# A change to a kernel

A Trainium2 kernel in raw Bass. Each change is traced through the code before it is run; then its result is given, and at the end why.

## The inputs

From the reference program:

~~~python
kernel_name = 'mk_xattn_seq_d2_seqx_r4_f3f353'
~~~

The reference program's inputs, by name, type and shape:

~~~text
x: float32 [8, 100, 512]
ctx_2048: float32 [8, 361, 512]
L0_xattn_w_q: float32 [512, 512]
L0_xattn_w_k: float32 [512, 512]
L0_xattn_w_v: float32 [512, 512]
L0_xattn_w_o: float32 [512, 512]
L0_xattn_alpha: float32 []
L1_xattn_ln1_scale: float32 [512]
L1_xattn_ln1_offset: float32 [512]
L1_xattn_wq1: float32 [512, 2048]
L1_xattn_bq1: float32 [2048]
L1_xattn_wk1: float32 [512, 2048]
L1_xattn_bk1: float32 [2048]
L1_xattn_wv1: float32 [512, 2048]
L1_xattn_bv1: float32 [2048]
L1_xattn_wo1: float32 [2048, 512]
L1_xattn_bo1: float32 [512]
L1_xattn_bias_k1: float32 [1, 1, 16, 128]
L1_xattn_bias_v1: float32 [1, 1, 16, 128]
L1_xattn_ln2_scale: float32 [512]
L1_xattn_ln2_offset: float32 [512]
L1_xattn_wq2: float32 [512, 2048]
L1_xattn_bq2: float32 [2048]
L1_xattn_wk2: float32 [512, 2048]
L1_xattn_bk2: float32 [2048]
L1_xattn_wv2: float32 [512, 2048]
L1_xattn_bv2: float32 [2048]
L1_xattn_wo2: float32 [2048, 512]
L1_xattn_bo2: float32 [512]
L1_xattn_bias_k2: float32 [1, 1, 16, 128]
L1_xattn_bias_v2: float32 [1, 1, 16, 128]
L1_xattn_ln_mlp_scale: float32 [512]
L1_xattn_ln_mlp_offset: float32 [512]
L1_xattn_w_fc1: float32 [512, 2048]
L1_xattn_b_fc1: float32 [2048]
L1_xattn_w_fc2: float32 [2048, 512]
L1_xattn_b_fc2: float32 [512]
~~~

## The kernel

This version passes the check below. Parts that the changes do not touch are left out, as marked.

~~~python
from contextlib import ExitStack
import numpy as np
import concourse.bass as bass
from concourse import mybir
F32 = mybir.dt.float32
F32R = mybir.dt.float32r
ACT = mybir.ActivationFunctionType
ALU = mybir.AluOpType
AX_X = mybir.AxisListType.X
P = 128
B, L, D = 8, 100, 512
S = 361
T = S + 1
H = 16
# ... lines 15 to 17 left out
NB = B // HALVES
N = NB * L
NQ = N // 2
CH = 121
CHUNKS = [(0, CH), (CH, CH), (2 * CH, T - 2 * CH)]
LAYERS = 2
# ... lines 24 to 26 left out
FULL_SCALE = float(D) ** -0.5
BQ, BK, BV, BIAS_K = range(4)
SCALE_COL, OFFSET_COL, RES_COL = range(3)
BLK = 125
SLOTS = 5
RING = SLOTS * L
BLOCKS = [(j * BLK, min(BLK, H * L - j * BLK)) for j in range(-(-H * L // BLK))]
# ... lines 34 to 56 left out
ORDER = [piece for place in PLACES for piece in pieces(place)]
# ... lines 58 to 61 left out
W_LAYER = len(ORDER)
# ... lines 63 to 84 left out
    order, before = products("start"), []
    for k, b in STEPS:
        order += products((k, b, "a")) + products((k, b, "m")) + before + products((k, b, "b"))
        before = attended(k, b)
# ... lines 89 to 92 left out
UNIT_OF = [next(k for k, unit in enumerate(UNITS) if sum(BLOCKS[unit[-1]]) >= (h + 1) * L) for h in range(H)]
def build(nc, xT_d, ctxT_d, ctx_d, l0w_d, alpha_d, head_w_d, cols_d, rows_d, norm_d, mlp_w_d, mlp_b_d, out_d):
# ... lines 95 to 97 left out
    with ExitStack() as ctx:
# ... lines 99 to 110 left out
        stats = sb("stats", [P, 2, 4])
# ... lines 112 to 120 left out
        c_hi = sb("ctxT_hi", [P, DC, NB * T], F32R)
        r_hi = sb("ctx_rows_hi", [P, NB * 3, D], F32R)
        with ExitStack() as loaded:
            c_in = sb("ctxT_in", [P, DC, NB * T], F32, loaded)
            r_in = sb("ctx_rows_in", [P, NB * 3, D], F32, loaded)
        c_lo = sb("ctxT_lo", [P, DC, NB * T], F32R)
        r_lo = sb("ctx_rows_lo", [P, NB * 3, D], F32R)
# ... lines 128 to 133 left out
        with ExitStack() as single:
# ... lines 135 to 137 left out
            with ExitStack() as batches:
                x1 = sb("x1", [P, DC, N], F32, batches)
                x1_hi, x1_lo = split("x1", [P, DC, N], batches)
                p0_hi, p0_lo = split("p0", [P, 2, 3, L], batches)
                u_rows = sb("u_rows", [P, 2, D], F32, batches)
                prob0 = sb("prob0", [P, 2, T], F32, batches)
# ... lines 144 to 172 left out
        prob = sb("prob", [P, 2, T])
# ... lines 174 to 178 left out
            key_stage = sb("key_stage", [P, KEYS, D], F32, before_layers)
        w_hi, w_lo = zip(*[split(f"wbuf{j}", [P, D]) for j in range(WBUFS)])
        stage = [sb(f"stage{j}", [P, D]) for j in range(STAGES)]
        w0 = sb("w0", [P, DC, LAYERS * H])
        psum = ctx.enter_context(nc.psum_tensor("psum", [P, 8, 512], F32))
        bank = [psum[:, j, :] for j in range(8)]
        S_BANK, PT_BANK, M_BANK = 0, 2, 3
        def sems(names):
            return [sem(n) for n in names.split()]
        const_ready, const0, rows_clear = sems("const_ready const0 rows_clear")
        alpha_ld, cols_ld, mlp_b_ld = sems("alpha_ld cols_ld mlp_b_ld")
        x_ld = [sem(f"x_ld{j}") for j in range(2)]
        xn_ld = sem("xn_ld")
        ct_ld = [sem(f"ct_ld{b}") for b in range(NB)]
        cr_ld = [sem(f"cr_ld{b}") for b in range(NB)]
        l0w_ld = [sem(f"l0w_ld{j}") for j in range(2 * DC)]
# ... lines 195 to 201 stand in the diff
        kb_ld = [sem(f"kb_ld{j}") for j in range(KEYS)]
        norm_ld, n_mean, n_cen, n_sq, n_var, n_sd, n_rstd, n_scaled, n_hi, n_lo = sems(
            "norm_ld n_mean n_cen n_sq n_var n_sd n_rstd n_scaled n_hi n_lo")
        stage_ld = [sem(f"stage_ld{j}") for j in range(STAGES)]
        w_hi_s, stage_free = sems("w_hi_s stage_free")
        s0_mm, s0_row, s0_out, s0_ld = sems("s0_mm s0_row s0_out s0_ld")
        dv_hi_s, dv_lo_s, dv_out = sems("dv_hi_s dv_lo_s dv_out")
        dv_ld = [sem(f"dv_ld{j}") for j in range(2)]
        y_mm, y_hi, y_done = sems("y_mm y_hi y_done")
        s_mm, s_col, s_max, s_exp, s_rcp, s_norm = sems("s_mm s_col s_max s_exp s_rcp s_norm")
        pt_mm, pt_hi, pt_lo, pb_hi, pb_lo, u_mm, u_hi, u_lo = sems("pt_mm pt_hi pt_lo pb_hi pb_lo u_mm u_hi u_lo")
        mstage_ld = [sem(f"mstage_ld{j}") for j in range(4)]
        w1_hi_s, w2_hi_s, w1_ready, w2_ready = sems("w1_hi_s w2_hi_s w1_ready w2_ready")
        g_mm, g_gelu, g_hi_s, g_lo_s, m_mm, m_add = sems("g_mm g_gelu g_hi_s g_lo_s m_mm m_add")
        landed = sem("landed")
        def wait(eng, s, count):
            if count > 0:
                eng.wait_ge(s, count)
# ... lines 220 to 225 left out
        def batch(b):
            return slice(b * L, (b + 1) * L)
        def slot(h):
            return slice(h % SLOTS * L, (h % SLOTS + 1) * L)
        def columns(ap):
            return ap.rearrange("p (b q) -> p b q", q=L)
# ... lines 232 to 245 left out
        def later_out(j, turn, m):
            n = (0, DC, 2 * DC)[j + turn] + m
            return n, bank[1 + n % 3][:, 0:N]
# ... lines 249 to 251 left out
        def mean_of(j, n):
            return bank[5 + n if j == BETWEEN else n][:, 0:NQ]
        def var_of(j, n):
            return bank[5 + n][:, NQ:N] if j == BETWEEN else bank[2 + n][:, 0:NQ]
        def made_bank(kind, n):
            return bank[M_BANK + (M_AT[kind, n] + 2) % MBUFS]
# ... lines 258 to 261 left out
        def mlp_out(m):
            return bank[(2, 3, 4, 7)[m]][:, 0:N]
        block = ctx.enter_context(nc.Block())
        @block.sync
        def _(sp):
            def load_ctx_columns(use, b):
                sp.dma_start(c_in[:, :, b * T:(b + 1) * T], ctxT_d[use % TURNS * NB + b]).then_inc(ct_ld[b], 16)
# ... lines 269 to 273 left out
            def load_key_weights(i):
                wait(sp, kw_s, i - KEYS + 1)
                sp.dma_start(kb[:, i % KEYS, :], diff_d[i].partition_broadcast(P)).then_inc(kb_ld[i % KEYS], 16)
                sp.dma_start(key_stage[:, i % KEYS, :], head_w_d[i * 4 + KINDS.index("q")]).then_inc(kb_ld[i % KEYS], 16)
            def load_weights(ph, i):
                kind, h = ORDER[i]
                wait(sp, stage_free, ph * W_LAYER + i - STAGES + 1)
                load_stage(ph * W_LAYER + i, head_w_d[((ph % LAYERS) * H + h) * 4 + KINDS.index(kind)])
            keys = iter(range(LAYERS * H))
            def some_key_weights(count):
                for _ in range(count):
                    load_key_weights(next(keys))
# ... lines 286 to 288 left out
            load_ctx_columns(0, 0)
            sp.wait_ge(diff_s, 1)
            sp.dma_start(diff_d, diff[:, 0, :]).then_inc(diff_out, 16)
            sp.dma_start(cols[:, :, :], cols_d).then_inc(cols_ld, 16)
            sp.dma_start(norm_p[:, :, :, :], norm_d.rearrange("l p c k -> p l c k")).then_inc(norm_ld, 16)
            load_ctx_rows(0, 0)
            load_ctx_columns(0, 1)
            load_ctx_rows(0, 1)
            load_ctx_columns(0, 2)
            load_ctx_rows(0, 2)
            load_ctx_columns(0, 3)
            sp.wait_ge(lw_mm, DC)
            sp.dma_start(x1[:, :, :], xT_d[1]).then_inc(x_ld[1], 16)
            load_ctx_rows(0, 3)
            sp.dma_start(alpha_col[:, :], alpha_d.partition_broadcast(P)).then_inc(alpha_ld, 16)
            sp.dma_start(mlp_b[:, :], mlp_b_d).then_inc(mlp_b_ld, 16)
            sp.wait_ge(dv_lo_s, 1)
            sp.dma_start(dv_d[0].rearrange("(h k) -> h k", k=P), dv_hi[:, :].bitcast(F32)).then_inc(dv_out, 16)
# ... lines 307 to 324 stand in the diff
                    sp.wait_ge(y_mm, ph * R_LAYER + R_AT["v", 2 * pair - 3] + 1)
                elif ph > 0:
                    sp.wait_ge(y_mm, ph * R_LAYER)
                else:
                    sp.wait_ge(rows_clear, 2)
                    sp.wait_ge(dv_out, 32)
                at = ((ph % LAYERS) * H + 2 * pair) * P
                for row, part in ((0, 0), (32, 0), (64, 1)):
                    sp.dma_start(dv3[row:row + 1, pair % 2, :].bitcast(F32), dv_d[part:part + 1, at:at + 2 * P])\
                      .then_inc(dv_ld[pair % 2], 16)
            for half in range(HALVES):
                for l in range(LAYERS):
                    ph = half * LAYERS + l
                    early = WBUFS + STAGES
                    if ph == 0:
                        for i in range(2, early):
                            load_weights(ph, i)
                    sp.wait_ge(s0_row, ph + 1)
                    wait(sp, s_col, ph * S_LAYER)
# ... lines 344 to 351 left out
                    for i in range(early, W_LAYER):
                        load_weights(ph, i)
                        if ORDER[i][0] == "v" and ORDER[i][1] % 2 == 0:
                            load_bias_rows(ph, ORDER[i][1] // 2)
                    if l + 1 < LAYERS:
                        for i in range(early):
                            load_weights(ph + 1, i)
                for fb in range(FB):
# ... lines 360 to 370 left out
                    if half + 1 < HALVES and 4 <= fb < 4 + 2 * NB:
                        (load_ctx_columns, load_ctx_rows)[fb % 2](TURNS, (fb - 4) // 2)
                if half + 1 < HALVES:
                    for i in range(early):
                        load_weights(ph + 1, i)
# ... lines 376 to 380 left out
        def _(pool):
            def copy(out, in_):
                return nc.gpsimd.tensor_tensor(out, in_, zero_col[0:in_.shape[0], :].broadcast_to(tuple(in_.shape)), ALU.add)
# ... lines 384 to 388 left out
            def ctx_rows_lo(use, b):
                at = slice(3 * b, 3 * b + 3)
                pool.wait_ge(cr_hi_s, use * NB + b + 1)
                nc.gpsimd.tensor_tensor(r_lo[0:CH, at, :], r_in[0:CH, at, :], r_hi[0:CH, at, :].bitcast(F32),
                                        ALU.subtract).then_inc(cr_lo_s, 1)
            def key_diff():
# ... lines 395 to 398 left out
                copy(dv_hi[:, :], diff[:, 1, :]).then_inc(dv_hi_s, 1)
# ... lines 400 to 405 left out
                nc.gpsimd.tensor_tensor(k_dot[:, :], k_dot[:, :], cols[:, BQ, :], ALU.mult).then_inc(kdot_done, 1)
            def key_weights(i):
# ... lines 408 to 411 left out
                wait(pool, kw_sum, i - len(kw) + 1)
                nc.gpsimd.tensor_tensor(kw[i % len(kw)][:, :, :], key_stage[:, i % KEYS, :].rearrange("p (c k) -> p c k", k=P),
                                        kb[:, i % KEYS, :].unsqueeze(1).broadcast_to((P, DC, P)), ALU.mult).then_inc(kw_s, 1)
            def split_weights(ph, i):
                use = ph * W_LAYER + i
                held = stage[use % STAGES][:, :]
                hi, lo = w_hi[i % WBUFS][:, :], w_lo[i % WBUFS][:, :]
                pool.wait_ge(stage_ld[use % STAGES], use // STAGES * 16 + 16)
                if i >= WBUFS:
                    user = ORDER[i - WBUFS]
                    pool.wait_ge(y_mm, ph * R_LAYER + R_AT[user] + OUTPUTS[user[0]])
                elif ph > 0:
                    user = ORDER[W_LAYER - WBUFS + i]
                    pool.wait_ge(y_mm, (ph - 1) * R_LAYER + R_AT[user] + OUTPUTS[user[0]])
                copy(hi, held).then_inc(w_hi_s, 1)
                pool.wait_ge(w_hi_s, ph * W_LAYER + i + 1)
                nc.gpsimd.tensor_tensor(lo, held, hi.bitcast(F32), ALU.subtract).then_inc(stage_free, 1)
            keys = iter(range(LAYERS * H))
            def some_key_weights(count):
                for _ in range(count):
                    key_weights(next(keys))
            key_diff()
# ... lines 434 to 462 stand in the diff
                            nc.gpsimd.memset(pb3[:, :, :].bitcast(F32), 0.0).then_inc(rows_clear, 1)
                        split_weights(ph, i)
                pool.wait_ge(y_mm, ph * R_LAYER + R_AT["v", H - 1] + 1)
                def w1_low(k):
                    pool.wait_ge(w1_hi_s, half * FB + k + 1)
                    nc.gpsimd.tensor_tensor(w1_lo[:, k % 2, :], mlp_stage[k % 4][:, 0, :],
                                            w1_hi[:, k % 2, :].bitcast(F32), ALU.subtract).then_inc(w1_ready, 1)
                def w2_low(k):
                    pool.wait_ge(w2_hi_s, half * FB + k + 1)
                    nc.gpsimd.tensor_tensor(w2_lo[:, k % 2, :], mlp_stage[k % 4][:, 1, :],
                                            w2_hi[:, k % 2, :].bitcast(F32), ALU.subtract).then_inc(w2_ready, 1)
                again = half + 1 < HALVES
                w1_low(0)
                w2_low(0)
                w1_low(1)
                for fb in range(FB):
# ... lines 479 to 482 left out
                    if again and fb in CTX_ROWS_AT:
                        ctx_rows_lo(TURNS, CTX_ROWS_AT.index(fb))
        @block.tensor
        def _(pe):
# ... lines 487 to 503 left out
            def key_bias():
                pe.wait_ge(kdot_done, 1)
                pe.wait_ge(lu_copied, TURNS * NB)
                for l in range(LAYERS):
                    mm = pe.matmul(bank[7][0:H, l:l + 1], k_dot[:, l * H:(l + 1) * H], mean_w[:, 0:1])
                mm.then_inc(b0_mm, 1)
            def single_head():
                def weights(j, c):
                    pe.wait_ge(l0w_ld[j * DC + c], 32)
                    for g in range(DC):
                        mm = pe.matmul(bank[j * DC + g], chunk(l0w[2 * j][:, c, :], g), l0w[2 * j + 1][:, c, :],
# ... lines 515 to 517 left out
                def queries0():
                    pe.wait_ge(x_lo_s, 1)
                    pe.wait_ge(lw_lo, DC)
                    for m in range(DC):
                        product(bank[m][:, 0:N], lambda c: chunk(qk_hi[:, c, :], m), lambda c: chunk(qk_lo[:, c, :], m),
                                lambda c: h_hi[:, c, :], lambda c: h_lo[:, c, :]).then_inc(lq_mm, 1)
                def queries1(m):
                    n, out = later_out(0, 0, m)
                    pe.wait_ge(x_lo_s, 2)
                    wait(pe, lr_done, n - 2)
                    product(out, lambda c: chunk(qk_hi[:, c, :], m), lambda c: chunk(qk_lo[:, c, :], m),
                            lambda c: x1_hi[:, c, :], lambda c: x1_lo[:, c, :]).then_inc(lr_mm, 1)
                def outputs(turn, m):
                    n, out = later_out(1, turn, m)
                    u_hi, u_lo = attended(turn)
                    pe.wait_ge(lu_lo, turn * NB + NB)
                    pe.wait_ge(lr_done, n - 2)
                    product(out, lambda c: chunk(vo_hi[:, c, :], m), lambda c: chunk(vo_lo[:, c, :], m),
                            lambda c: u_hi[:, c, :], lambda c: u_lo[:, c, :]).then_inc(lr_mm, 1)
                def scores0(g):
                    turn, b = divmod(g, NB)
                    pe.wait_ge(ct_lo_s, g + 1)
                    if turn == 1:
                        pe.wait_ge(lr_done, DC)
                    wait(pe, ls_exp, g - 1)
                    if g < 2:
                        pe.wait_ge(lw_lo, DC + g + 1)
                    ctx_b = slice(b * T, (b + 1) * T)
# ... lines 546 to 552 stand in the diff
                    for t, (t0, rows) in enumerate(CHUNKS):
                        mm = pe.transpose(bank[6][0:rows, t * L:(t + 1) * L], prob0[0:L, g % 2, t0:t0 + rows], ident[0:L, 0:L])
                    mm.then_inc(lp_mm, 1)
                def attend0(g):
                    b = g % NB
                    pe.wait_ge(lp_lo, g + 1)
                    pe.wait_ge(cr_lo_s, g + 1)
                    if g == 0:
                        pe.wait_ge(lw_lo, 2 * DC)
                    wait(pe, lu_copied, g)
                    for t, (_, rows) in enumerate(CHUNKS):
                        mm = mm3(bank[7][0:L, :], p0_hi[0:rows, g % 2, t, :], p0_lo[0:rows, g % 2, t, :],
                                 r_hi[0:rows, 3 * b + t, :], r_lo[0:rows, 3 * b + t, :], start=(t == 0), stop=(t == 2))
                    mm.then_inc(lu_mm, 1)
                def turned(g):
                    pe.wait_ge(lu_copied, g + 1)
                    wait(pe, lu_lo, g)
                    for m in range(DC):
                        mm = pe.transpose(bank[0][:, m * L:(m + 1) * L], chunk(u_rows[0:L, g % 2, :], m), ident[0:L, 0:L])
# ... lines 572 to 600 left out
                turned(3)
                scores0(5)
                outputs(0, 0)
                turn_probs0(4)
                outputs(0, 1)
                attend0(4)
                turn_probs0(5)
                scores0(6)
                turned(4)
                attend0(5)
                scores0(7)
                turned(5)
                turn_probs0(6)
                outputs(0, 2)
                attend0(6)
                turn_probs0(7)
                turned(6)
# ... lines 618 to 623 stand in the diff
            def mean_sums(j, x, added):
                for c in range(DC):
                    added(c)
                    for n in range(2):
                        mm = pe.matmul(mean_of(j, n), mean_w[:, :], x[:, c, piece(n)], start=(c == 0), stop=(c == DC - 1))
                        if c == DC - 1:
                            mm.then_inc(n_mean, 1)
            def keep_busy(count):
                for _ in range(count):
                    pe.matmul(bank[4][:, 0:P], mean_w[:, :], mean_w[:, :], start=True, stop=True)
            def square_sums(j):
                if j == BETWEEN:
                    pe.wait_ge(n_cen, n_chunks(j, 1, DC - 1))
                else:
                    keep_busy(BUSY_AT_CENTRE)
                for n in range(2):
                    for c in range(DC):
# ... lines 641 to 643 left out
            def layer(half, l):
                ph = half * LAYERS + l
                j = norm_at(half, l)
                if j != BETWEEN:
# ... lines 648 to 652 left out
                    keep_busy(BUSY_AT_ROOTS)
# ... lines 654 to 664 left out
                def weights(kind, h):
                    i = W_AT[kind, h]
                    pe.wait_ge(stage_free, ph * W_LAYER + i + 1)
                    return w_hi[i % WBUFS], w_lo[i % WBUFS]
                def bias_scores(n):
# ... lines 670 to 674 left out
                    product_of_norm(bank[PT_BANK][0:H, piece(n)], lambda c: w0_hi[:, c, first],
# ... lines 676 to 715 left out
                def scores(k, b, x):
                    i = S_AT[k, b, x]
                    f0, rows = BLOCKS[UNITS[k][x]]
                    last_head = (f0 + rows - 1) // L
                    pe.wait_ge(y_done, ph * R_LAYER + R_AT["k", last_head] + DC)
                    wait(pe, s_exp, ph * S_LAYER + i - 1)
                    ctx_b = slice(b * T, (b + 1) * T)
                    product(bank[S_BANK + i % 2][0:rows, 0:T], lambda c: a_hi[:, c, b, ring(f0, rows)],
                            lambda c: a_lo[:, c, b, ring(f0, rows)], lambda c: c_hi[:, c, ctx_b],
                            lambda c: c_lo[:, c, ctx_b]).then_inc(s_mm, 1)
                def turn_probs(k, b, x):
# ... lines 727 to 732 left out
                    wait(pe, pt_lo, turn)
                    for t, (t0, t_rows) in enumerate(CHUNKS):
                        mm = pe.transpose(bank[PT_BANK][0:t_rows, t * PT_STEP:t * PT_STEP + rows],
# ... lines 736 to 800 left out
            def mlp_block(half):
# ... lines 802 to 809 left out
                else:
                    keep_busy(BUSY_AT_ROOTS)
                def first_hidden(fb, n):
                    pe.wait_ge(w1_ready, half * FB + fb + 1)
                    done = product_of_norm(bank[fb % 2][:, piece(n)], lambda c: chunk(w1_hi[:, fb % 2, :], c),
# ... lines 815 to 817 left out
                def hidden(fb):
                    pe.wait_ge(w1_ready, half * FB + fb + 1)
                    pe.wait_ge(g_lo_s, half * FB + fb - 1)
                    product(bank[fb % 2][:, 0:N], lambda c: chunk(w1_hi[:, fb % 2, :], c),
# ... lines 822 to 844 left out
        def _(act):
            def copy(out, in_):
                return nc.scalar.activation(out, in_, ACT.Copy)
            def ctx_columns_hi(use, b):
                ctx_b = slice(b * T, (b + 1) * T)
                act.wait_ge(ct_ld[b], use * 16 + 16)
                copy(c_hi[:, :, ctx_b], c_in[:, :, ctx_b]).then_inc(ct_hi_s, 1)
            def ctx_rows_hi(use, b):
                at = slice(3 * b, 3 * b + 3)
                act.wait_ge(cr_ld[b], use * 16 + 16)
                copy(r_hi[0:CH, at, :], r_in[0:CH, at, :]).then_inc(cr_hi_s, 1)
            def single_head():
# ... lines 857 to 860 left out
                def weights_hi(j):
                    for g in range(j * DC, j * DC + DC):
                        act.wait_ge(lw_mm, g + 1)
                        copy((qk_hi, vo_hi)[j][:, g % DC, :], bank[g]).then_inc(lw_hi, 1)
                def queries0_hi(m):
                    act.wait_ge(lq_mm, m + 1)
                    copy(q2_hi[:, m, :], bank[m][:, 0:N]).then_inc(lq_hi, 1)
                def queries1_hi(m):
                    n, out = later_out(0, 0, m)
                    act.wait_ge(lr_mm, n + 1)
                    copy(q2_hi[:, m, :], out).then_inc(lr_hi, 1)
                def exp0(g):
                    act.wait_ge(ls_neg, g + 1)
                    wait(act, lp_mm, g - 1)
                    st = stats[0:L, g % 2, :]
                    nc.scalar.activation(prob0[0:L, g % 2, 1:T], bank[4 + g % 2][0:L, 1:T], ACT.Exp, bias=st[:, 1:2],
                                         scale=FULL_SCALE, accum_out=st[:, 2:3]).then_inc(ls_exp, 1)
                def probs0_hi(g):
                    act.wait_ge(lp_mm, g + 1)
                    wait(act, lu_mm, g - 1)
# ... lines 881 to 888 stand in the diff
                        .then_inc(lu_hi, 1)
                def x1_hi_parts():
                    act.wait_ge(x_ld[1], 16)
                    copy(x1_hi[:, :, :], x1[:, :, :]).then_inc(x_hi_s, 1)
                act.wait_ge(x_ld[0], 16)
                copy(h_hi[:, :, :], xT[:, :, :]).then_inc(x_hi_s, 1)
                ctx_columns_hi(0, 0)
                weights_hi(0)
                ctx_rows_hi(0, 0)
                ctx_columns_hi(0, 1)
                queries0_hi(0)
                ctx_rows_hi(0, 1)
                queries0_hi(1)
                queries0_hi(2)
# ... lines 903 to 921 stand in the diff
                probs0_hi(2)
                ctx_columns_hi(1, 1)
                queries1_hi(2)
                turned_hi(1)
                rows_of(2)
                probs0_hi(3)
                ctx_rows_hi(1, 0)
                queries1_hi(3)
# ... lines 930 to 942 stand in the diff
                turned_hi(4)
                exp0(6)
                rows_of(5)
                turned_hi(5)
                probs0_hi(6)
                exp0(7)
                rows_of(6)
                probs0_hi(7)
                turned_hi(6)
                rows_of(7)
                turned_hi(7)
            def load_table(function):
                at = (ACT.Exp, ACT.Gelu, ACT.Sqrt).index(function)
                nc.scalar.activation(unused[:, at:at + 1], eps_col[:, :], function)
            def norm_squares(j, n):
                for c in range(DC):
# ... lines 959 to 970 left out
            def layer(half, l):
                ph = half * LAYERS + l
                if ph == 0:
                    act.wait_ge(b0_mm, 1)
                    nc.scalar.activation(s0_bias[:, :], bank[7][0:H, 0:LAYERS], ACT.Copy, scale=HEAD_SCALE * D)\
# ... lines 976 to 983 left out
                def bias_row():
                    act.wait_ge(s0_mm, ph * 2 + 2)
                    act.wait_ge(b0_s, 1)
                    nc.scalar.activation(s0_rows[:, :].rearrange("h (q b) -> h b q", b=NB),
                                         bank[PT_BANK][0:H, 0:N].rearrange("h (b q) -> h b q", q=L), ACT.Identity,
                                         bias=s0_bias[:, l:l + 1], scale=HEAD_SCALE).then_inc(s0_row, 1)
# ... lines 990 to 998 left out
                def through_keys_hi(h):
                    for m in range(DC):
                        nc.scalar.activation(a_hi[:, m, :, slot(h)], made("k", h, m), ACT.Copy, scale=HEAD_SCALE)\
# ... lines 1002 to 1009 left out
                def exps(k, b, x):
# ... lines 1011 to 1015 left out
                    else:
                        wait(act, pt_mm, ph * S_LAYER)
                    st = stats[0:rows, i % 2, :]
                    nc.scalar.activation(prob[0:rows, i % 2, :], bank[S_BANK + i % 2][0:rows, 0:T], ACT.Exp,
                                         bias=st[:, 0:1], accum_out=st[:, 2:3]).then_inc(s_exp, 1)
                def probs_hi(k, b, x):
# ... lines 1022 to 1024 left out
                    turned = bank[PT_BANK][0:CH, 0:3 * PT_STEP].rearrange("p (t q) -> p t q", q=PT_STEP)[:, :, 0:rows]
                    wait(act, pb_hi, ph * len(STEPS) + STEPS.index((k, b)))
                    copy(pT_hi[0:CH, :, pt_columns(k, x)], turned).then_inc(pt_hi, 1)
                def first_rows_hi(k, b):
                    act.wait_ge(pt_hi, ph * S_LAYER + T_AT[k, b, len(UNITS[k]) - 1] + 1)
                    for row in (0, 64):
                        for c0, c1, to in ring_parts(k):
                            kept = copy(pb3[row:row + 1, b, to], pT_hi[0:1, 0, c0:c1].bitcast(F32))
                    kept.then_inc(pb_hi, 1)
                def attended_hi(k, b):
                    per = DC // PARTS[k]
                    for part in range(PARTS[k]):
# ... lines 1037 to 1039 left out
                        for c0, c1, to in ring_parts(k):
                            kept = copy(a_hi[:, part * per:(part + 1) * per, b, to], held[:, :, c0:c1])
# ... lines 1042 to 1045 left out
                wait(act, landed, half * (DC * 16) + 16)
# ... lines 1047 to 1090 left out
            def mlp_block(half):
                def w1_high(k):
# ... lines 1093 to 1095 left out
                    copy(w1_hi[:, k % 2, :], mlp_stage[k % 4][:, 0, :]).then_inc(w1_hi_s, 1)
                def w2_high(k):
# ... lines 1098 to 1100 left out
                    copy(w2_hi[:, k % 2, :], mlp_stage[k % 4][:, 1, :]).then_inc(w2_hi_s, 1)
# ... lines 1102 to 1111 left out
                for fb in range(FB):
                    act.wait_ge(g_mm, half * FB + fb + 1)
                    nc.scalar.activation(bank[fb % 2][:, 0:N], bank[fb % 2][:, 0:N], ACT.Gelu, bias=mlp_b[:, fb:fb + 1])\
# ... lines 1115 to 1118 left out
                    copy(g_hi[:, fb % 2, :], bank[fb % 2][:, 0:N]).then_inc(g_hi_s, 1)
# ... lines 1120 to 1123 left out
                    if again and fb in CTX_COLUMNS_AT:
                        ctx_columns_hi(TURNS, CTX_COLUMNS_AT.index(fb))
# ... lines 1126 to 1143 left out
        def _(dve):
# ... lines 1145 to 1150 left out
            def low_scaled(out, value, scale, hi):
                return nc.vector.scalar_tensor_tensor(out=out, in0=value, scalar=scale, in1=hi.bitcast(F32), op0=ALU.mult,
                                                      op1=sub)
            def ctx_columns_lo(use, b):
                dve.wait_ge(ct_hi_s, use * NB + b + 1)
                ctx_b = slice(b * T, (b + 1) * T)
                low(c_lo[:, :, ctx_b], c_in[:, :, ctx_b], c_hi[:, :, ctx_b]).then_inc(ct_lo_s, 1)
            def key_sums(i):
                dve.wait_ge(kw_s, i + 1)
                nc.vector.tensor_reduce(w0[:, :, i], kw[i % len(kw)][:, :, :], AX_X, ALU.add).then_inc(kw_sum, 1)
            keys = iter(range(LAYERS * H))
            def some_key_sums(count):
                for _ in range(count):
                    key_sums(next(keys))
            def key_parts(l):
                at = slice(l * H, (l + 1) * H)
                dve.wait_ge(kw_sum, (l + 1) * H)
                nc.vector.tensor_copy(w0_hi[:, :, at], w0[:, :, at]).then_inc(w0_hi_s, 1)
                dve.wait_ge(w0_hi_s, l + 1)
                low(w0_lo[:, :, at], w0[:, :, at], w0_hi[:, :, at]).then_inc(w0_s, 1)
            def single_head():
                def weights_lo(j):
                    for g in range(j * DC, j * DC + DC):
                        dve.wait_ge(lw_hi, g + 1)
                        low((qk_lo, vo_lo)[j][:, g % DC, :], bank[g], (qk_hi, vo_hi)[j][:, g % DC, :]).then_inc(lw_lo, 1)
                def queries0_lo(m):
                    dve.wait_ge(lq_hi, m + 1)
                    low(q2_lo[:, m, :], bank[m][:, 0:N], q2_hi[:, m, :]).then_inc(lq_lo, 1)
                def queries1_lo(m):
                    n, out = later_out(0, 0, m)
                    dve.wait_ge(lr_hi, n + 1)
                    low(q2_lo[:, m, :], out, q2_hi[:, m, :]).then_inc(lr_done, 1)
                def maxima0(g):
                    st = stats[0:L, g % 2, :]
                    dve.wait_ge(ls_mm, g + 1)
# ... lines 1186 to 1198 stand in the diff
                        p0_hi[0:CH, g % 2, :, :].rearrange("p t q -> p (t q)")).then_inc(lp_lo, 1)
                def turned_lo(g):
                    u_hi, u_lo = attended(g // NB)
                    dve.wait_ge(lu_hi, g + 1)
                    low(u_lo[:, :, batch(g % NB)], bank[0][:, 0:DC * L].rearrange("p (m q) -> p m q", q=L),
                        u_hi[:, :, batch(g % NB)]).then_inc(lu_lo, 1)
                def residual(turn, m):
                    n, out = later_out(1, turn, m)
                    dve.wait_ge(lr_mm, n + 1)
                    nc.vector.scalar_tensor_tensor(out=(x0_out, xT)[turn][:, m, :], in0=out, scalar=alpha_col[:, 0:1],
                                                   in1=(xT, x1)[turn][:, m, :], op0=ALU.mult, op1=ALU.add)\
                        .then_inc(lr_done, 1)
                dve.wait_ge(x_hi_s, 1)
                low(h_lo[:, :, :], xT[:, :, :], h_hi[:, :, :]).then_inc(x_lo_s, 1)
                ctx_columns_lo(0, 0)
                weights_lo(0)
                ctx_columns_lo(0, 1)
                queries0_lo(0)
                queries0_lo(1)
                queries0_lo(2)
                ctx_columns_lo(0, 2)
# ... lines 1220 to 1284 stand in the diff
                for c in range(DC):
                    nc.vector.tensor_tensor(cen[:, n, c, :], x[:, c, piece(n)], mean_of(j, n), sub).then_inc(n_cen, 1)
            def norm_invert(j, n):
                dve.wait_ge(n_sd, n_pieces(j, n))
                nc.vector.reciprocal(var_of(j, n), var_of(j, n)).then_inc(n_rstd, 1)
            def norm_scale(j, n):
                dve.wait_ge(n_rstd, n_pieces(j, n))
                for c in range(DC):
                    scale = norm_p[:, j % (LAYERS + 1), c, SCALE_COL:SCALE_COL + 1]
                    nc.vector.scalar_tensor_tensor(out=cen[:, n, c, :], in0=cen[:, n, c, :], scalar=scale, in1=var_of(j, n),
                                                   op0=ALU.mult, op1=ALU.mult).then_inc(n_scaled, 1)
            def norm_lo(j, n):
                for c in range(DC):
                    dve.wait_ge(n_hi, n_chunks(j, n, c))
                    low_biased(h_lo[:, c, piece(n)], cen[:, n, c, :],
                               norm_p[:, j % (LAYERS + 1), c, OFFSET_COL:OFFSET_COL + 1], h_hi[:, c, piece(n)])\
                        .then_inc(n_lo, 1)
            def norm_dve(j):
                norm_centre(j, xT, 0)
                norm_centre(j, xT, 1)
                if j == 0:
                    some_key_sums(4)
                for n in range(2):
                    norm_invert(j, n)
                    norm_scale(j, n)
                    norm_lo(j, n)
            def add(out, value, x, l, m, first):
                if first:
                    bias = norm_p[:, l, m, RES_COL:RES_COL + 1]
                    return nc.vector.scalar_tensor_tensor(out=out, in0=value, scalar=bias, in1=x, op0=ALU.add, op1=ALU.add)
                return nc.vector.tensor_tensor(out, value, x, ALU.add)
            def layer(half, l):
                ph = half * LAYERS + l
# ... lines 1318 to 1324 stand in the diff
                def hi_made(kind, h, m=0):
                    at = W_AT[kind, h]
                    dve.wait_ge(y_hi, ph * (R_LAYER - H * DC) + sum(OUTPUTS[x] for x, _ in ORDER[:at] if x != "o") + m + 1)
                def bias_of(kind, h):
                    return cols[:, kind, l * H + h:l * H + h + 1]
                def queries_lo(h):
                    hi_made("q", h)
                    q_hi, q_lo = made_queries(h)
                    low_biased(q_lo, made("q", h), bias_of(BQ, h), q_hi).then_inc(y_done, 1)
                def through_keys_lo(h):
                    for m in range(DC):
                        hi_made("k", h, m)
                        low_scaled(a_lo[:, m, :, slot(h)], made("k", h, m), HEAD_SCALE, a_hi[:, m, :, slot(h)])\
                            .then_inc(y_done, 1)
                def values_lo(h):
                    hi_made("v", h)
# ... lines 1341 to 1352 left out
                def maxima(k, b, x):
# ... lines 1354 to 1357 left out
                    scored = bank[S_BANK + i % 2][0:rows, 0:T]
                    nc.vector.tensor_copy(scored[:, 0:1], s0_cols[0:rows, j, b:b + 1]).then_inc(s_col, 1)
                    dve.wait_ge(s_col, ph * S_LAYER + i + 1)
                    nc.vector.tensor_reduce(stats[0:rows, i % 2, 0:1], scored, AX_X, ALU.max, negate=True).then_inc(s_max, 1)
                def normalise(k, b, x):
                    i = S_AT[k, b, x]
                    rows = BLOCKS[UNITS[k][x]][1]
                    st = stats[0:rows, i % 2, :]
                    dve.wait_ge(s_exp, ph * S_LAYER + i + 1)
                    nc.vector.reciprocal(st[:, 3:4], st[:, 2:3]).then_inc(s_rcp, 1)
                    dve.wait_ge(s_rcp, ph * S_LAYER + i + 1)
                    nc.vector.tensor_scalar(prob[0:rows, i % 2, :], prob[0:rows, i % 2, :], st[:, 3:4], None, ALU.mult)\
                        .then_inc(s_norm, 1)
                def probs_lo(k, b, x):
# ... lines 1372 to 1374 left out
                    turned = bank[PT_BANK][0:CH, 0:3 * PT_STEP].rearrange("p (t q) -> p t q", q=PT_STEP)[:, :, 0:rows]
                    wait(dve, pb_lo, ph * len(STEPS) + STEPS.index((k, b)))
# ... lines 1377 to 1450 left out
            def mlp_block(half):
                again = half + 1 < HALVES
                norm_dve(norm_at(half, LAYERS))
                def half_columns_lo(b, part):
                    dve.wait_ge(ct_hi_s, TURNS * NB + b + 1)
                    ctx_b = slice(b * T, (b + 1) * T)
                    c = slice(part * DC // 2, (part + 1) * DC // 2)
                    low(c_lo[:, c, ctx_b], c_in[:, c, ctx_b], c_hi[:, c, ctx_b]).then_inc(ct_lo_s, 1)
                def gate_lo(fb):
                    dve.wait_ge(g_hi_s, half * FB + fb + 1)
                    low(g_lo[:, fb % 2, :], bank[fb % 2][:, 0:N], g_hi[:, fb % 2, :]).then_inc(g_lo_s, 1)
# ... lines 1462 to 1495 left out
def kernel(**inputs):
# ... lines 1497 to 1506 left out
    def layer_w(i):
        w = {n: a[f"L1_xattn_{n}{i}"] for n in ("wq", "wk", "wv", "wo")}
        return np.stack([head_cols(w["wq"]), w["wk"].T.reshape(H, P, D), head_cols(w["wv"]), w["wo"].reshape(H, P, D)], 1)
    def norm_cols(*names):
        return np.stack([a[f"L1_xattn_{n}"].reshape(DC, P).T for n in names], 2)
# ... lines 1512 to 1515 left out
    arrays = {
        "xT": rows(x.transpose(0, 2, 1)),
        "ctxT": rows(np.moveaxis(context[:, :T], 1, 2)),
        "ctx": context,
        "l0_w": np.stack([rows(a["L0_xattn_w_q"]), rows(a["L0_xattn_w_k"]), rows(a["L0_xattn_w_v"]),
                          rows(a["L0_xattn_w_o"].T)]),
        "alpha": a["L0_xattn_alpha"].reshape(1),
        "head_w": np.concatenate([layer_w(1), layer_w(2)]).reshape(LAYERS * H * 4, P, D),
        "cols": np.stack([both(n).reshape(LAYERS * H, P).T for n in ("bq", "bk", "bv", "bias_k")], 1),
# ... lines 1525 to 1529 left out
        "mlp_b": a["L1_xattn_b_fc1"].reshape(FB, P).T,
# ... lines 1531 to 1539 left out
    return np.ascontiguousarray(r.results[0]["out_dram"].transpose(0, 3, 2, 1)).reshape(B, L, D)
~~~

## The check

Each version is built for the chip and then run in the instruction-level simulator with its race detector on. The run must end, and the outputs must be finite and agree with the reference within bounds. A version can fail by a data race, a semaphore race, a deadlock, NaN or inf, wrong values, a read of memory that it has not written, or a refusal by the build. The simulator fills memory that was never written with NaN and refuses most reads of bytes that still belong to an earlier tile.

## Change 1, to the kernel above

~~~diff
--- before.py
+++ after.py
@@ -195,7 +195,7 @@
         x_hi_s, x_lo_s, ct_hi_s, ct_lo_s, cr_hi_s, cr_lo_s = sems("x_hi_s x_lo_s ct_hi_s ct_lo_s cr_hi_s cr_lo_s")
         lw_mm, lw_hi, lw_lo, lq_mm, lq_hi, lq_lo, lr_mm, lr_hi, lr_done = sems(
             "lw_mm lw_hi lw_lo lq_mm lq_hi lq_lo lr_mm lr_hi lr_done")
-        ls_mm, ls_max, ls_neg, ls_exp, ls_rcp, ls_norm = sems("ls_mm ls_max ls_neg ls_exp ls_rcp ls_norm")
+        ls_mm, ls_max, ls_neg, ls_exp, ls_rcp = sems("ls_mm ls_max ls_neg ls_exp ls_rcp")
         lp_mm, lp_hi, lp_lo, lu_mm, lu_copied, lt_mm, lu_hi, lu_lo = sems("lp_mm lp_hi lp_lo lu_mm lu_copied lt_mm lu_hi lu_lo")
         rows_ld, diff_s, diff_out, kw_s, kw_sum, w0_hi_s, w0_s, kdot_s, kdot_done, b0_mm, b0_s = sems(
             "rows_ld diff_s diff_out kw_s kw_sum w0_hi_s w0_s kdot_s kdot_done b0_mm b0_s")
@@ -307,18 +307,22 @@
             sp.dma_start(dv_d[1].rearrange("(h k) -> h k", k=P), dv_lo[:, :].bitcast(F32)).then_inc(dv_out, 16)
             sp.wait_ge(diff_out, 16)
             some_key_weights(KEYS)
-            for b in range(NB):
+            for b in range(3):
                 sp.wait_ge(ls_mm, b + 1)
                 load_ctx_columns(1, b)
+            some_key_weights(1)
+            sp.wait_ge(ls_mm, NB)
+            load_ctx_columns(1, NB - 1)
+            some_key_weights(1)
             for b in range(NB):
                 sp.wait_ge(lu_mm, b + 1)
                 load_ctx_rows(1, b)
-                some_key_weights((2, 2, 1, 3)[b])
-            some_key_weights(12)
+                some_key_weights((2, 2, 1, 5)[b])
+            for i in range(2):
+                load_weights(0, i)
+            some_key_weights(8)
             sp.wait_ge(lr_done, 2 * DC)
             sp.dma_start(out_d[1], x0_out[:, :, :]).then_inc(landed, 16)
-            for i in range(2):
-                load_weights(0, i)
             some_key_weights(LAYERS * H - KEYS - 20)
             def load_bias_rows(ph, pair):
                 if pair >= 2:
@@ -434,29 +438,25 @@
             ctx_rows_lo(0, 0)
             ctx_rows_lo(0, 1)
             ctx_rows_lo(0, 2)
-            some_key_weights(1)
+            some_key_weights(3)
             ctx_rows_lo(0, 3)
             some_key_weights(3)
             ctx_rows_lo(1, 0)
             some_key_weights(2)
             ctx_rows_lo(1, 1)
+            some_key_weights(1)
+            ctx_rows_lo(1, 2)
             some_key_weights(2)
-            ctx_rows_lo(1, 2)
-            some_key_weights(1)
             ctx_rows_lo(1, 3)
-            some_key_weights(14)
-            split_weights(0, 0)
-            split_weights(0, 1)
-            some_key_weights(LAYERS * H - 23)
+            some_key_weights(LAYERS * H - 11)
             for half in range(HALVES):
                 for l in range(LAYERS):
                     ph = half * LAYERS + l
-                    for i in range(2 if ph == 0 else 0, W_LAYER):
-                        if ph == 0 and i == 2:
-                            pool.wait_ge(kw_sum, LAYERS * H)
+                    for i in range(W_LAYER):
                         if norm_at(half, l) == BETWEEN and i == STAGES:
                             pool.wait_ge(n_lo, n_chunks(BETWEEN, 0, DC - 1))
                         if ph == 0 and i == WBUFS - 1:
+                            pool.wait_ge(kw_sum, LAYERS * H)
                             pool.wait_ge(dv_out, 32)
                             pool.wait_ge(lr_mm, 3 * DC)
                             nc.gpsimd.memset(dv3[:, :, :].bitcast(F32), 0.0).then_inc(rows_clear, 1)
@@ -546,7 +546,7 @@
                     product(bank[4 + g % 2][0:L, 0:T], lambda c: q2_hi[:, c, batch(b)], lambda c: q2_lo[:, c, batch(b)],
                             lambda c: c_hi[:, c, ctx_b], lambda c: c_lo[:, c, ctx_b]).then_inc(ls_mm, 1)
                 def turn_probs0(g):
-                    pe.wait_ge(ls_norm, g + 1)
+                    pe.wait_ge(ls_exp, g + 1)
                     if g == 0:
                         pe.wait_ge(lw_lo, DC + 3)
                     wait(pe, lp_lo, g)
@@ -618,6 +618,7 @@
                 outputs(0, 3)
                 attend0(7)
                 turned(7)
+                keep_busy(6)
                 key_bias()
                 for m in range(DC):
                     outputs(1, m)
@@ -881,8 +882,10 @@
                     copy(p0_hi[0:CH, g % 2, :, :].rearrange("p t q -> p (t q)"), bank[6][0:CH, 0:3 * L]).then_inc(lp_hi, 1)
                 def rows_of(g):
                     act.wait_ge(lu_mm, g + 1)
+                    act.wait_ge(ls_rcp, g + 1)
                     wait(act, lt_mm, g - 1)
-                    copy(u_rows[0:L, g % 2, :], bank[7][0:L, :]).then_inc(lu_copied, 1)
+                    nc.scalar.activation(u_rows[0:L, g % 2, :], bank[7][0:L, :], ACT.Copy, scale=stats[0:L, g % 2, 3:4])\
+                      .then_inc(lu_copied, 1)
                 def turned_hi(g):
                     act.wait_ge(lt_mm, g + 1)
                     copy(attended(g // NB)[0][:, :, batch(g % NB)], bank[0][:, 0:DC * L].rearrange("p (m q) -> p m q", q=L))\
@@ -903,19 +906,19 @@
                 ctx_columns_hi(0, 2)
                 queries0_hi(3)
                 weights_hi(1)
+                ctx_columns_hi(0, 3)
                 ctx_rows_hi(0, 2)
-                ctx_columns_hi(0, 3)
                 exp0(0)
                 x1_hi_parts()
+                probs0_hi(0)
                 exp0(1)
-                probs0_hi(0)
+                exp0(2)
                 ctx_rows_hi(0, 3)
-                exp0(2)
                 rows_of(0)
                 probs0_hi(1)
                 exp0(3)
+                queries1_hi(0)
                 turned_hi(0)
-                queries1_hi(0)
                 ctx_columns_hi(1, 0)
                 queries1_hi(1)
                 rows_of(1)
@@ -930,13 +933,13 @@
                 turned_hi(2)
                 ctx_columns_hi(1, 2)
                 rows_of(3)
+                turned_hi(3)
                 ctx_rows_hi(1, 1)
-                turned_hi(3)
                 exp0(4)
+                exp0(5)
+                ctx_columns_hi(1, 3)
+                probs0_hi(4)
                 ctx_rows_hi(1, 2)
-                exp0(5)
-                probs0_hi(4)
-                ctx_columns_hi(1, 3)
                 rows_of(4)
                 probs0_hi(5)
                 ctx_rows_hi(1, 3)
@@ -1186,13 +1189,11 @@
                     nc.vector.reduce_max(st[:, 0:1], bank[4 + g % 2][0:L, 1:T], AX_X).then_inc(ls_max, 1)
                     dve.wait_ge(ls_max, g + 1)
                     nc.vector.tensor_scalar(st[:, 1:2], st[:, 0:1], -FULL_SCALE, None, ALU.mult).then_inc(ls_neg, 1)
-                def normalise0(g):
+                def reciprocal0(g):
                     st = stats[0:L, g % 2, :]
-                    p = prob0[0:L, g % 2, 1:T]
                     dve.wait_ge(ls_exp, g + 1)
+                    wait(dve, lu_copied, g - 1)
                     nc.vector.reciprocal(st[:, 3:4], st[:, 2:3]).then_inc(ls_rcp, 1)
-                    dve.wait_ge(ls_rcp, g + 1)
-                    nc.vector.tensor_scalar(p, p, st[:, 3:4], None, ALU.mult).then_inc(ls_norm, 1)
                 def probs0_lo(g):
                     dve.wait_ge(lp_hi, g + 1)
                     low(p0_lo[0:CH, g % 2, :, :].rearrange("p t q -> p (t q)"), bank[6][0:CH, 0:3 * L],
@@ -1220,65 +1221,69 @@
                 queries0_lo(3)
                 weights_lo(1)
                 nc.vector.memset(prob0[:, :, 0:1], 0.0)
+                maxima0(0)
                 ctx_columns_lo(0, 3)
-                maxima0(0)
-                normalise0(0)
+                reciprocal0(0)
                 maxima0(1)
+                probs0_lo(0)
+                maxima0(2)
                 dve.wait_ge(x_hi_s, 2)
                 low(x1_lo[:, :, :], x1[:, :, :], x1_hi[:, :, :]).then_inc(x_lo_s, 1)
-                normalise0(1)
-                probs0_lo(0)
-                maxima0(2)
-                normalise0(2)
+                reciprocal0(1)
                 maxima0(3)
                 some_key_sums(1)
                 probs0_lo(1)
-                normalise0(3)
+                queries1_lo(0)
                 turned_lo(0)
-                queries1_lo(0)
                 ctx_columns_lo(1, 0)
                 queries1_lo(1)
                 some_key_sums(1)
+                reciprocal0(2)
                 probs0_lo(2)
                 ctx_columns_lo(1, 1)
+                queries1_lo(2)
                 turned_lo(1)
-                queries1_lo(2)
+                some_key_sums(1)
+                reciprocal0(3)
                 probs0_lo(3)
+                some_key_sums(1)
                 queries1_lo(3)
                 turned_lo(2)
+                ctx_columns_lo(1, 2)
                 some_key_sums(2)
-                ctx_columns_lo(1, 2)
                 turned_lo(3)
                 maxima0(4)
-                normalise0(4)
                 maxima0(5)
-                probs0_lo(4)
-                normalise0(5)
+                reciprocal0(4)
+                some_key_sums(1)
                 dve.wait_ge(alpha_ld, 16)
                 residual(0, 0)
+                ctx_columns_lo(1, 3)
+                probs0_lo(4)
                 some_key_sums(1)
                 residual(0, 1)
-                ctx_columns_lo(1, 3)
+                reciprocal0(5)
                 probs0_lo(5)
                 maxima0(6)
                 turned_lo(4)
-                normalise0(6)
-                some_key_sums(3)
+                some_key_sums(1)
+                reciprocal0(6)
                 maxima0(7)
                 turned_lo(5)
                 probs0_lo(6)
-                normalise0(7)
                 some_key_sums(2)
+                reciprocal0(7)
                 residual(0, 2)
+                some_key_sums(1)
+                probs0_lo(7)
                 turned_lo(6)
-                probs0_lo(7)
-                some_key_sums(3)
+                some_key_sums(2)
                 residual(0, 3)
-                some_key_sums(3)
+                some_key_sums(2)
                 turned_lo(7)
                 key_parts(0)
                 for m in range(DC):
-                    some_key_sums((2, 1, 1, 0)[m])
+                    some_key_sums((4, 3, 2, 1)[m])
                     residual(1, m)
             def norm_centre(j, x, n):
                 dve.wait_ge(n_mean, n_pieces(j, n))
@@ -1318,7 +1323,7 @@
                 if norm_at(half, l) != BETWEEN:
                     norm_dve(norm_at(half, l))
                 if ph == 0:
-                    some_key_sums(LAYERS * H - 24)
+                    some_key_sums(LAYERS * H - 30)
                 def made(kind, h, m=0):
                     n = R_AT[kind, h] + m
                     return columns(made_bank("y", n)[:, 0:N])
~~~

### Trace

1. The diff, in order.
- `ls_norm` is dropped.
- SP: key loads go between the turn-1 column loads. The counts become 1, 1, (2,2,1,5), 8. `load_weights(0, 0/1)` moves ahead of the `lr_done` wait.
- Pool: key products become 3, 3, 2, 1, 2, then 21. Splits 0 and 1 move to the main loop. `kw_sum >= 32` moves from i == 2 to i == WBUFS-1.
- PE: `turn_probs0` waits on `ls_exp`. `keep_busy(6)` writes bank 4.
- ACT: `rows_of` scales bank 7 by `stats[..., 3:4]` and waits on `ls_rcp`. Several calls are reordered.
- DVE: `normalise0` becomes `reciprocal0`. Order and sum counts change, and the layer gets 32-30.

2. Is the result still the same mathematically? `exp0` writes columns 1..361 of prob0 and accumulates their sum in st[2]. Column 0 is zero. The division used to precede the transpose and the product with the context rows. The denominator is one value per query row, and `bank[7][0:L, :]` has queries as partitions, so `scale=stats[0:L, g % 2, 3:4]` is the same factor. Unnormalised values are at most 1 and sums at most 361, so the hi/lo split stays well scaled.

3. Is the operand legal? The Trainium skill's "ScalarE: Activation LUTs" gives ACTIVATE a scale that is an immediate or a per-partition pointer. A [100,1] fp32 SBUF scale with a PSUM input fits that. Nothing printed forbids it for Copy.

4. Who orders prob0 for the transpose? ACT writes columns 1.. and increments `ls_exp`, on which PE waits. The column-0 memset is on DVE without an increment. It precedes `maxima0(0)`, whose `ls_neg` gates `exp0(0)`. DVE is a strict FIFO, so the chain memset, `ls_neg`, `ls_exp`, PE holds. For g=2, `exp0` waits `lp_mm >= 1`, so the transpose of slot 0 is over.

5. Can st[3] be overwritten before `rows_of` reads it? `reciprocal0(g)` waits `lu_copied >= g-1`. For g=2 that is 1, so `rows_of(0)` has finished; for g=7 it is 6, so `rows_of(5)` has.
Can st[2] be overwritten before the reciprocal? `exp0(g+2)` needs `ls_neg` g+3. DVE places reciprocal 0 before maxima 2, 1 before 3, 2 before 4, 3 before 5, 4 before 6 and 5 before 7. The same placement protects st[1], since each reciprocal waits for its exp. Later layer writes to these columns follow through DVE and ACT order and the waits between the two.

6. Do the opening streams cycle? ACT: exp 0, x1_hi, probs_hi 0, exp 1, exp 2, rows_hi(0,3), rows_of 0, probs_hi 1, exp 3, queries1_hi 0, turned_hi 0. DVE: maxima 0, columns_lo(0,3), rcp 0, maxima 1, probs_lo 0, maxima 2, x1_lo, rcp 1, maxima 3.
- probs_lo 0 needs probs_hi 0, which is before exp 1.
- exp 2 needs maxima 2, which sits directly behind probs_lo 0.
- rows_of 0 needs rcp 0.
x1_lo now follows maxima 2, so a PE order with `queries1(0)` ahead of `scores0(2)` would hang; probs_hi 0 now precedes exp 1, so `scores0(3)` ahead of `turn_probs0(0)` would hang too. Those PE lines are left out. ACT takes `queries1_hi(0)` only after exp 3, which points to a later position.

7. The queries1/turned swap. `queries1(0)` on PE must precede `turned(1)` and `attend0(2)`, because the old ACT put queries1_hi(0) before rows_of(1). Nothing earlier on PE needs turned_hi(0), so the swap cannot block. q2_hi is rewritten after exp 3, which followed `ls_mm` 4, so the scores of turn 0 have read it.

8. Middle and last groups. DVE: maxima 4, maxima 5, rcp 4 (`lu_copied` 3), a key sum, residual 0, columns_lo(1,3), probs_lo 4, a key sum, residual 1, rcp 5 (`lu_copied` 4), probs_lo 5, maxima 6, turned_lo 4. ACT: exp 4, exp 5, columns_hi(1,3), probs_hi 4, rows_hi(1,2), rows_of 4, probs_hi 5. rows_of 4 needs rcp 4, already passed; maxima 6 needs `scores0(6)`, after `attend0(4)` and `turn_probs0(5)`, both fed. At the tail rcp 7 needs `lu_copied` 6; rows_of 5 has rcp 6's predecessor and runs before exp 7. rows_of 7 then finds `ls_rcp` 8.

9. Key counts. Sums before `key_parts(0)`: 1+1+1+1+2+1+1+1+2+1+2+2 = 16, just what `kw_sum >= 16` asks. Then 4+3+2+1 gives 26, `norm_dve` 4 gives 30, and the layer 2 gives 32. Pool: 11+21 = 32. SP: KEYS+20+(32-KEYS-20) = 32.
Taking the tight case of two key slots and two kw slots: kw(2) needs key 2 (after `ls_mm` 3) and sum 1 (after maxima 3). kw(3) needs sum 2, kw(5) sum 4 after probs_lo 3. ctx_rows_lo(0,3) is ahead of kw(3), so `attend0(3)` is fed. kw(7) needs sum 6, kw(8) sum 7, kw(10) sum 9, before ctx_rows_lo(1,3). Each is met earlier on DVE. Keys 9..13 need up to `kw_s` 12, keys 14..21 up to 20; SP's `lr_done` 8 does not depend on keys 14..21, and keys 9..13 are loaded ahead of that wait.

10. `keep_busy(6)` writes bank 4. Its last readers are maxima 6 and exp 6. `turned(7)` waits `lu_copied >= 8`, and rows_of 7 follows exp 6 on ACT, which follows maxima 6. Residuals use banks 1 to 3 and bank 7 is separate. mean_w's writer is left out, but an engine's start-up writes precede many increments PE has taken. The name is bound if `single_head()` is called after the definitions; that call is left out.

11. Aliased buffers. `w_hi`, `w_lo` and `stage` are allocated after scopes closed, so they may lie over earlier buffers. Splits 0 and 1 go only later, which is safer. The `kw_sum` wait at WBUFS-1 equals the old place if WBUFS is 3; its value is left out. Stage 0 and 1 are now loaded after `lu_mm >= 4` and the key waits rather than after `lr_done >= 8`. Whether they overlay prob0 or q2, still live there, depends on left-out allocation lines.

12. Forecast: the printed lines support a pass. The riskiest new access is ACT's read of `stats[..., 3:4]`; `act.wait_ge(ls_rcp, g + 1)` closes its read and `wait(dve, lu_copied, g - 1)` its overwrite. What remains is the earlier stage load, as a possible race, and then the unseen PE order, as a possible hang.

Verdict before the run: it passes the check (chance of passing: 75 in 100).

### Result

The version passed the check.

## Why change 1 passed

A near version failed with a data race:

~~~text
RaceCondition: Single-core race (core 0)
WRITE(stats) without proper synchronization with prior op READ(stats) which is DVE instruction #28, but this WRITE is only synchronized with DVE instructions through #27.
Prior Instruction I-20708 : DVE Reciprocal wait:S[ls_exp]>=1 out=[dt.float32@stats_set+3:[[8, 100], [1, 1]]] in=[dt.float32@stats_set+2:[[8, 100], [1, 1]]]  update:S[ls_rcp]++1
[cut]
~~~

From that version to this one:

~~~diff
--- before.py
+++ after.py
@@ -1224,8 +1224,8 @@
                 maxima0(0)
                 ctx_columns_lo(0, 3)
+                reciprocal0(0)
                 maxima0(1)
                 probs0_lo(0)
                 maxima0(2)
-                reciprocal0(0)
                 dve.wait_ge(x_hi_s, 2)
                 low(x1_lo[:, :, :], x1[:, :, :], x1_hi[:, :, :]).then_inc(x_lo_s, 1)
~~~

The fragile place is the exp sum in `stats[0:L, g % 2, 2:3]`. Groups 0 and 2 share slot 0. `exp0(2)` overwrites the sum through `accum_out=st[:, 2:3]`, and `reciprocal0(0)` must have read it first. `exp0` has no wait on `ls_rcp`; its only guard on the DVE side is `act.wait_ge(ls_neg, g + 1)`. That wait covers the reciprocal only if the reciprocal is issued on the DVE before the `ls_neg` increment of `maxima0(2)`. The DVE is a strict FIFO by the skill page.

Here `reciprocal0(0)` stands before `maxima0(1)`, so `ls_neg` >= 3 implies it is done.

In the near version it stood just after `maxima0(2)`. The message names the DVE Reciprocal that reads `stats_set+2`, instruction #28, and a WRITE synchronised only through #27. #27 is likely the negating `tensor_scalar` of `maxima0(2)`, and the WRITE is likely `exp0(2)`; the message prints neither. The old kernel had `normalise0(0)` before `maxima0(2)`, which gave the same cover.

The deciding rule comes from the code and the message: a wait covers only what was issued up to the awaited increment. The later pairs hold alike: reciprocals 1 to 5 precede maxima 3 to 7. The reciprocal at +3 is guarded by `ls_rcp` and `wait(dve, lu_copied, g - 1)`.

On a chip. No chip run of this version is shown, and a pass in the simulator leaves that open.

The trace in hindsight. The forecast was right. Step 5 decided it: it asked whether st[2] could be overwritten and listed reciprocal 0 before maxima 2 through 5 before 7, which matches the diff. Recounted: 16 sums before `key_parts(0)`, then 26, 30 and 32; Pool 11 + 21 = 32; SP 20 after the first KEYS.

Step 12 names the `3:4` column as riskiest, while the near version broke at `2:3`. Steps 6 and 7 rested partly on the left-out PE order, step 9 on assumed slot counts, step 10 on the unseen `single_head()` call and `mean_w` writer, and step 11 on unseen allocations and WBUFS. The pass settles these doubts for the simulator only.

To carry over. When a reader of a double-buffered statistic is moved on its queue, check that it still precedes the increment that releases the next writer of the same slot, if that writer waits on nothing from the reader itself.
